# A change to a kernel

A Trainium2 kernel in raw Bass. Each change is traced through the code before it is run; then its result is given, and at the end why.

## The inputs

From the reference program:

~~~python
kernel_name = 'mk_perceiver_d2_seqx_r8_040a48'
~~~

The reference program's inputs, by name, type and shape:

~~~text
x: float32 [16, 64, 128]
ctx_1024: float32 [16, 1601, 128]
L0_xattn_wq: float32 [128, 128]
L0_xattn_bq: float32 [128]
L0_xattn_wk: float32 [128, 128]
L0_xattn_bk: float32 [128]
L0_xattn_wv: float32 [128, 128]
L0_xattn_bv: float32 [128]
L0_xattn_wo: float32 [128, 128]
L0_xattn_bo: float32 [128]
L0_attn_W_KQV: float32 [384, 128]
L0_attn_W_O: float32 [128, 128]
L0_ffn_router_w: float32 [8, 128]
L0_ffn_w1: float32 [128, 1024]
L0_ffn_w2: float32 [1024, 128]
L1_xattn_ln1_w: float32 [128]
L1_xattn_ln1_b: float32 [128]
L1_xattn_ln2_w: float32 [128]
L1_xattn_ln2_b: float32 [128]
L1_xattn_Wq: float32 [128, 1024]
L1_xattn_Wkv: float32 [128, 2048]
L1_xattn_Wo: float32 [1024, 128]
L1_attn_time_decay: float32 [16, 1]
L1_attn_time_first: float32 [16, 1]
L1_attn_time_mix: float32 [1, 1, 128]
L1_attn_Wk: float32 [128, 128]
L1_attn_Wv: float32 [128, 128]
L1_attn_Wr: float32 [128, 128]
L1_attn_Wo: float32 [128, 128]
L1_ffn_w1: float32 [128, 512]
L1_ffn_b1: float32 [512]
L1_ffn_w2: float32 [512, 128]
L1_ffn_b2: float32 [128]
~~~

## The kernel

This version passes the check below. Parts that the changes do not touch are left out, as marked.

~~~python
import math
from contextlib import ExitStack
import concourse.bass as bass
from concourse import mybir
ALU = mybir.AluOpType
ACT = mybir.ActivationFunctionType
AX_X = mybir.AxisListType.X
F32 = mybir.dt.float32
F32R = mybir.dt.float32r
U32 = mybir.dt.uint32
P = 128
D = 128
BATCH, SEQ, CTX = 16, 64, 1601
# ... lines 14 to 16 left out
PAIRS = HEADS // 2
QUAD = 4
# ... lines 19 to 35 left out
def quad_chunk(c, width):
    return slice(c * BANK, min((c + 1) * BANK, width))
# ... lines 38 to 43 left out
    def sem(name):
        made.append(nc.alloc_semaphore(tag + name, num=FIRST_SEMAPHORE + len(made)))
        return made[-1]
# ... lines 47 to 71 left out
def attend(nc, g, lay, ctx):
# ... lines 73 to 75 left out
    sem = semaphores_of_part(nc, ctx, tag)
# ... lines 77 to 87 left out
    maxima_of = (slice(places[0], places[1] + widths[1]), slice(places[2], places[3]), slice(places[3], score_end))
    exps_of = (slice(places[0], places[1] + widths[1]), slice(places[2], score_end))
    probs_of = (slice(0, starts[2]), slice(starts[2], keys))
    chunk_max = sb("chunk_max", [P, 2, len(maxima_of)])
    neg_max = sb("neg_max", [P, 2])
    sums = sb("sums", [P, 2, QUAD, len(exps_of)])
# ... lines 94 to 103 left out
    turned, high_done, low_done = sem("turned"), sem("high_done"), sem("low_done")
# ... lines 105 to 107 left out
    own.sb, own.sem, own.score_ps, own.turn_ps = sb, sem, score_ps, turn_ps
# ... lines 109 to 157 left out
    def _(pe):
# ... lines 159 to 166 left out
        def turn(k, kind, s, c):
            pair = k * SLOTS + s - 1
            first = kind == "first" and s == 1
            if c >= 2 or not first:
                pe.wait_ge(low_done, CHUNKS * pair + c - 1)
# ... lines 172 to 175 left out
        def weigh_values(k, i, part):
            e, q = DUOS * k + i, 4 * k + i // 2
            m, u = quad_of(i // 2)
            if part == 0:
                pe.wait_ge(low_done, (e + 1) * DUO * CHUNKS)
# ... lines 181 to 186 left out
        def body(k, kind):
            for s in range(SLOTS):
# ... lines 189 to 194 left out
                for c in range(CHUNKS):
                    if before and c % 2 == 0:
                        pe.wait_ge(exp_done, (pair - 1) * 2 + c // 2 + 1)
                    place, cols = slice(places[c], places[c] + widths[c]), slice(starts[c], starts[c] + widths[c])
# ... lines 199 to 235 left out
    def _(act):
# ... lines 237 to 259 left out
        def body(k, kind):
            for s in range(SLOTS):
# ... lines 262 to 271 left out
                for c, cols in enumerate(exps_of):
                    nc.scalar.activation(prob[s % 2][:, probs_of[c]], score_ps[:, cols], ACT.Exp, bias=neg_max[:, s % 2:s % 2 + 1],
                                         accum_out=sums[:, (s // QUAD) % 2, j, c:c + 1]).then_inc(exp_done, 1)
# ... lines 275 to 291 left out
    def _(dve):
# ... lines 293 to 295 left out
        def low_halves(k, s, c):
# ... lines 297 to 299 left out
            if c < 3:
                part = (slice(None), slice(4 * c, 4 * c + 4), slice(P * j, P * j + P))
                last = nc.vector.tensor_tensor(p_lo[u][part], turn_ps[c % 2][:].rearrange("p (t q) -> p t q", t=4), p_hi[u][part].bitcast(F32), ALU.subtract)
            else:
                part = (slice(0, TAIL), slice(12, 14), slice(P * j, P * j + P))
                last = nc.vector.tensor_tensor(p_lo[u][part], turn_ps[1][0:TAIL, 0:2 * P].rearrange("p (t q) -> p t q", t=2),
                                               p_hi[u][part].bitcast(F32), ALU.subtract)
            last.then_inc(low_done, 1)
        def denominators(q, par):
# ... lines 309 to 311 left out
            nc.vector.tensor_reduce(den[:], sums[:, par], AX_X, ALU.add).then_inc(den_done, 1)
# ... lines 313 to 407 left out
def cross_attention_0(nc, g, dram):
# ... lines 409 to 415 left out
    with ExitStack() as ctx:
        def sb(name, shape, dt=F32):
            return ctx.enter_context(nc.sbuf_tensor("a_" + name, shape, dt))
        sem = semaphores_of_part(nc, ctx, "a_")
# ... lines 420 to 588 left out
        def _(pe):
# ... lines 590 to 603 left out
            def side_product(side):
# ... lines 605 to 614 left out
                if what == "max":
# ... lines 616 to 619 left out
                    if i < 3 * QUAD:
                        c = i % 3
                        last = of_pair(bank[:], i // 3, slice(c * BANK, c * BANK + BANK))
                    else:
                        for j in range(QUAD):
                            last = of_pair(bank[:, 66 * j:66 * j + 66], j, slice(3 * BANK, CTX + 1))
# ... lines 626 to 826 left out
        def _(dve):
# ... lines 828 to 858 left out
            def take_keys(job):
# ... lines 860 to 864 left out
                nc.vector.scalar_tensor_tensor(k_lo[:, cols], scratch[:, 0:widths[c]], bk[:], k_hi[:, cols].bitcast(F32),
                                               ALU.add, ALU.subtract).then_inc(job_taken, 1)
            def high_queries(i):
                v, cols = i % GROUPS, slice(i // GROUPS * BANK, i // GROUPS * BANK + BANK)
                nc.vector.tensor_copy(q_st[:, v, cols].bitcast(F32R), q_raw[i % 2][:]).then_inc(q_high, 1)
            def low_queries(i):
                v, cols = i % GROUPS, slice(i // GROUPS * BANK, i // GROUPS * BANK + BANK)
                dve.wait_ge(q_high, i + 1)
                nc.vector.tensor_tensor(q_st[64:ONES_AT, v, cols], q_raw[i % 2][64:ONES_AT], q_st[64:ONES_AT, v, cols],
                                        ALU.subtract).then_inc(q_split, 1)
            def take_low_keys(b, c, bank):
                cols = quad_chunk(c, CTX)
                dve.wait_ge(k_high, CHUNKS * b + c + 1)
                nc.vector.scalar_tensor_tensor(k_lo[:, cols], bank[:, 0:widths[c]], bk[:], k_hi[:, cols].bitcast(F32),
                                               ALU.add, ALU.subtract).then_inc(first_low[b], 1)
            def normed_tokens(i):
                nc.vector.tensor_scalar(xn[:, i, :], g.x_tok[:, i, :], mean_var[:, i, 0:1], rstd[:, i:i + 1],
                                        ALU.subtract, ALU.mult).then_inc(xn_done, 1)
# ... lines 883 to 898 left out
            nc.vector.tensor_scalar(rstd[:], mean_var[:, :, 1], LN_EPS, None, ALU.add).then_inc(eps, 1)
# ... lines 900 to 932 left out
            nc.vector.tensor_tensor(g.rest_0[4][:], scratch[:, 0:D], g.rest_0[4][:], ALU.add).then_inc(wo_masked, 1)
# ... lines 934 to 948 left out
EXPERTS, FF_BLOCKS = 8, 4
# ... lines 950 to 960 left out
    sem = semaphores_of_part(nc, ctx, tag)
# ... lines 962 to 977 left out
def load_fold_weights(sp, g, dram, loaded):
    sp.dma_start(g.fold_raw[:, 0:PAIRS, :], dram.L1_xattn_Wq.rearrange("d (n k) -> d n k", k=P)).then_inc(loaded, 16)
    for i in range(2):
        blocks = slice(i * PAIRS, i * PAIRS + PAIRS)
        sp.dma_start(g.fold_raw[:, PAIRS:3 * PAIRS, :][:, blocks, :],
                     dram.L1_xattn_Wkv.rearrange("d (n k) -> d n k", k=P)[:, blocks, :]).then_inc(loaded, 16)
# ... lines 984 to 1002 left out
def rest_of_layer_0(nc, g, dram):
# ... lines 1004 to 1006 left out
    with ExitStack() as ctx:
# ... lines 1008 to 1011 left out
        sem = semaphores_of_part(nc, ctx, "b_")
# ... lines 1013 to 1083 left out
        def _(pool):
# ... lines 1085 to 1087 left out
            nc.gpsimd.tensor_tensor(g.x_tok[:, 0, :], g.x_tok[:, 0, :], bo[:], ALU.add).then_inc(biased, 1)
# ... lines 1089 to 1097 left out
            nc.gpsimd.tensor_tensor(g.x_tok[:, 1:TOK_TILES, :], g.x_tok[:, 1:TOK_TILES, :],
                                    bo[:].unsqueeze(1).broadcast_to([P, TOK_TILES - 1, D]), ALU.add).then_inc(biased, 1)
            for t in range(LAST + 1):
                a, b, c, e = tiles_at(t)
                if a is not None:
# ... lines 1103 to 1107 left out
                    nc.gpsimd.tensor_tensor(kq[:], rot1[:], rot2[:], ALU.add).then_inc(kq_done, 1)
# ... lines 1109 to 1118 left out
                if c is not None:
# ... lines 1120 to 1125 left out
                    nc.gpsimd.tensor_tensor(lat[c % 2][:], lat_w[:], ln2_b[:], ALU.add).then_inc(lat_done, 1)
# ... lines 1127 to 1129 left out
        def _(pe):
# ... lines 1131 to 1157 left out
            def fold(i):
# ... lines 1159 to 1163 left out
                half = slice(64 * (i % 2), 64 * (i % 2) + 64)
# ... lines 1165 to 1308 left out
        def _(sc_e):
# ... lines 1310 to 1321 left out
            def take_fold(i):
                heads = slice(i // 2 * 4 + i % 2, i // 2 * 4 + i % 2 + 3, 2)
# ... lines 1324 to 1391 left out
        def _(dve):
            tt, ts, stt, reduce = nc.vector.tensor_tensor, nc.vector.tensor_scalar, nc.vector.scalar_tensor_tensor, nc.vector.tensor_reduce
            cos, sin = (g.consts[:, col:col + SEQ].unsqueeze(1).broadcast_to([P, 4, SEQ]) for col in (C_COS, C_SIN))
            iota = g.consts[:, C_IOTA:C_IOTA + EXPERTS]
            def statistics(i, n, rows, gain, floor):
# ... lines 1397 to 1400 left out
                ts(eps[i][:], mean_var[i][:, 1:2], gain, floor, ALU.mult, ALU.add).then_inc(eps_done[i], 1)
            def normalise(i, n, out, rows, done):
                dve.wait_ge(rstd_done[i], n + 1)
                ts(out, rows, mean_var[i][:, 0:1], rstd[i][:], ALU.subtract, ALU.mult).then_inc(done, 1)
# ... lines 1405 to 1408 left out
            def add_input(a):
                dve.wait_ge(projected, a + 1)
                dve.wait_ge(biased, min(a + 1, 2))
                tt(x1[a % 2][:], x1_ps, g.x_tok[:, a, :], ALU.add).then_inc(x1_done, 1)
# ... lines 1413 to 1418 left out
            def take_fold(i):
                heads = slice(i // 2 * 4 + i % 2, i // 2 * 4 + i % 2 + 3, 2)
# ... lines 1421 to 1426 left out
            for t in range(LAST + 1):
# ... lines 1428 to 1431 left out
                if b is not None:
# ... lines 1433 to 1435 left out
                    tt(sc[:], s_ps[:].rearrange("p i (h k) -> p (i h) k", k=SEQ), top[:].unsqueeze(2).broadcast_to([P, HEADS, SEQ]),
                       ALU.subtract).then_inc(shifted, 1)
# ... lines 1438 to 1449 left out
                if c is not None:
                    n = c + 1
                    dve.wait_ge(raised, n)
                    ts(gate[:], gate[:], 1.0, None, ALU.add).then_inc(gate_1, 1)
# ... lines 1454 to 1459 left out
                    ts(total[:], best[:, 0:1], best[:, 1:2], 1e-20, ALU.add, ALU.add).then_inc(total_done, 1)
# ... lines 1461 to 1471 left out
                    tt(cw[:], cw[:], cw1[:], ALU.add).then_inc(cw_done, 1)
                if a is not None:
# ... lines 1474 to 1476 left out
                    tt(rot1[:], qk_ps[:, 0:256].rearrange("p (m q) -> p m q", q=SEQ), cos, ALU.mult).then_inc(rot1_done, 1)
                    tt(rot2[:], qk_ps[:, 256:512].rearrange("p (m q) -> p m q", q=SEQ), sin, ALU.mult).then_inc(rot2_done, 1)
# ... lines 1479 to 1483 left out
                    tt(v_bd[a % 2][:].rearrange("p g h n -> p (g h) n")[:, :, 0:16], v_ps.rearrange("p (m n) -> p m n", n=16),
# ... lines 1485 to 1492 left out
                    tt(k_bd[:], kq[:, 0:2, :].unsqueeze(2).broadcast_to([P, 2, 4, SEQ]),
                       scaled[:].unsqueeze(1).unsqueeze(3).broadcast_to([P, 2, 4, SEQ]), ALU.mult).then_inc(k_bd_done, 1)
                if b is not None:
# ... lines 1496 to 1498 left out
                    for i in range(2):
                        rows = slice(64 * i, 64 * i + 64)
                        pv = pv_ps[rows].rearrange("p (m r n) -> p m r n", r=2, n=18)[:, :, i, :]
                        nc.vector.reciprocal(rden[rows], pv[:, :, 16:18]).then_inc(rden_done, 1)
                    for i in range(2):
                        rows = slice(64 * i, 64 * i + 64)
                        pv = pv_ps[rows].rearrange("p (m r n) -> p m r n", r=2, n=18)[:, :, i, :]
                        dve.wait_ge(rden_done, 2 * b + i + 1)
                        tt(attn[rows].rearrange("p m (h n) -> p m h n", h=2), pv[:, :, 0:16].rearrange("p m (h n) -> p m h n", h=2),
                           rden[rows].unsqueeze(3).broadcast_to([SEQ, PAIRS, 2, E0]), ALU.mult).then_inc(attn_done, 1)
                if c is not None:
                    for i in range(EXPERTS):
                        bank, at = divmod(i, HALF)
                        if i == 0:
                            dve.wait_ge(cw_done, c + 1)
                        if at == 0:
                            dve.wait_ge(expert_done, 2 * c + bank + 1)
                        if i:
                            dve.wait_ge(mixed, EXPERTS * c + i)
                        stt(g.x_tok[:, c, :], h_ps[:, bank, P * at:P * at + P], cw[:, i:i + 1], (g.x_tok[:, c, :] if i else x2[c % 2][:]),
                            ALU.mult, ALU.add).then_inc(mixed, 1)
                    dve.wait_ge(mixed, EXPERTS * (c + 1))
                    statistics(2, c, g.x_tok[:, c, :], 1.0 + LN_EPS, LN_EPS * LN_EPS)
                if b is not None:
                    dve.wait_ge(attended, b + 1)
                    tt(x2[b % 2][:], x2_ps, x1[b % 2][:], ALU.add).then_inc(x2_done, 1)
                    dve.wait_ge(x2_done, b + 1)
                    statistics(1, b, x2[b % 2][:], 1.0, LN_EPS)
                if c is not None:
                    if c:
                        dve.wait_ge(latw_done, c)
                    normalise(2, c, xc[:], g.x_tok[:, c, :], xc_done)
                if t + 1 < TOK_TILES:
                    add_input(t + 1)
                if b is not None:
                    if b:
                        dve.wait_ge(xb_turned, b)
                    normalise(1, b, xb[:], x2[b % 2][:], xb_done)
                if t + 1 < TOK_TILES:
                    input_statistics(t + 1)
                if t == 0:
                    take_fold(1)
                if t == 1:
                    take_fold(7)
GROUPS = 4
DUET = TOK_TILES // GROUPS
def rest_of_layer_1(nc, g, dram, out):
    K_CEILING, K_EPS = math.exp(60.0), 1e-16
    TO_256TH, TO_QUARTER = 1.5 * 2.0 ** 15, 1.5 * 2.0 ** 21
    TO_FLOOR = 0.125 - 2.0 ** -9
    groups = range(GROUPS)
    last = GROUPS - 1
    WIDE = DUET * P
    SEQS = DUET * 2
    with ExitStack() as ctx:
        sb, _, bank, sem, sems = scope(nc, ctx, "d_")
        def each(name, shape):
            return [sb(f"{name}{n}", shape) for n in groups]
        ident = g.consts[:, C_IDENT:C_IDENT + P]
        raw, mix, decay_in, first_in, w1, b1, w2, b2 = g.rest_1
        w_mix, w_unmix, w_o = sb("w_mix", [P, 3, D]), sb("w_unmix", [P, 3, D]), sb("w_o", [P, D])
        unmix, decay, first, tiny = sb("unmix", [P, 1]), sb("decay", [P, 1]), sb("first", [P, 1]), sb("tiny", [P, 1])
        to_left, to_right, seen = sb("to_left", [P, 1]), sb("to_right", [P, 1]), sb("seen", [P, 1])
        decay_rows = sb("decay_rows", [P, 2 * SEQS, SEQ + 1])
        half = sb("half", [P, DUET])
        stats_a, spread_a, var_a, rstd_a, norm_a = (each("a" + n, shape) for n, shape in (
            ("stats", [P, DUET, 6]), ("spread", [P, DUET, 2]), ("var", [P, DUET]), ("rstd", [P, DUET]), ("norm", [P, DUET, D])))
        stats_b, spread_b, var_b, rstd_b, norm_b = (each("b" + n, shape) for n, shape in (
            ("stats", [P, DUET, 6]), ("spread", [P, DUET, 2]), ("var", [P, DUET]), ("rstd", [P, DUET]), ("norm", [P, DUET, D])))
        xp, kv, past = each("xp", [P, SEQS, SEQ + 1]), each("kv", [P, 2 * SEQS, SEQ + 1]), each("past", [P, 2 * SEQS, SEQ + 1])
        k_raw, gate, k_first = each("k_raw", [P, SEQS, SEQ]), each("gate", [P, SEQS, SEQ]), each("k_first", [P, SEQS, SEQ])
        top, low, rwkv = each("top", [P, SEQS, SEQ]), each("low", [P, SEQS, SEQ]), each("rwkv", [P, SEQS, SEQ])
        x5, xn_t, x6 = each("x5", [P, DUET, D]), each("xn_t", [P, WIDE]), each("x6", [P, DUET, D])
        h, left, rest, g_left, g_right, val = (each(n, [P, FF_BLOCKS, WIDE]) for n in (
            "h", "left", "rest", "g_left", "g_right", "val"))
        turn_ps, kr_ps, v_ps, proj_ps, turn2_ps, out_ps = (bank(n, [P, BANK], 1)[0] for n in (
            "turn_ps", "kr_ps", "v_ps", "proj_ps", "turn2_ps", "out_ps"))
        h_ps = bank("h_ps", [P, 2, WIDE], 2)
        s = Named()
        s.raw_turned, s.w_mixed, s.w_exp, s.constants, s.edges, s.unmixed, s.decay_done = sems(
            "raw_turned w_mixed w_exp constants edges unmixed decay_done")
        s.a_stats, s.a_spread, s.a_var, s.a_rstd, s.a_norm = sems("a_stats a_spread a_var a_rstd a_norm")
        s.b_stats, s.b_spread, s.b_var, s.b_rstd, s.b_norm = sems("b_stats b_spread b_var b_rstd b_norm")
        s.turned, s.xp_done, s.kr_done, s.v_done, s.k_exp, s.gated = sems("turned xp_done kr_done v_done k_exp gated")
        s.k_done, s.kv_done, s.k_first, s.past_done, s.top_done, s.low_done = sems("k_done kv_done k_first past_done top_done low_done")
        s.inverse, s.ratio, s.rwkv_done, s.projected, s.x5_done = sems("inverse ratio rwkv_done projected x5_done")
        s.turned2, s.xn_copied, s.hidden, s.h_done, s.h_rounded, s.left_done, s.rest_done = sems(
# ... lines 1586 to 1591 stand in the diff
        def seqs(ps, i):
            return ps[:, WIDE * i:WIDE * i + WIDE].rearrange("p (s q) -> p s q", s=SEQS)
        def flat(rows):
            return rows[:].rearrange("p m q -> p (m q)")
        out_rows = [ps[:, WIDE:WIDE + D] for ps in (out_ps, turn2_ps)]
        @block.sync
        def _(sp):
            for n in groups:
                sp.wait_ge(s.out_done, n + 1)
                for t in range(DUET):
                    sp.dma_start(out[2 * (DUET * n + t):2 * (DUET * n + t) + 2].rearrange("b s d -> (b s) d"), x6[n][:, t]).then_inc(s.stored, 16)
            sp.wait_ge(s.stored, 16 * TOK_TILES)
        @block.tensor
        def _(pe):
            def turn(n):
                pe.wait_ge(s.a_norm, n + 1)
                if n > 0:
                    pe.wait_ge(s.xp_done, n)
                for t in range(DUET):
                    tr = nc.tensor.transpose(turn_ps[:, P * t:P * t + P], norm_a[n][:, t], ident)
                tr.then_inc(s.turned, 1)
            def keys_gates_values(n):
                pe.wait_ge(s.xp_done, n + 1)
                now, before = xp[n][:, :, 1:SEQ + 1], xp[n][:, :, 0:SEQ]
                if n > 0:
                    pe.wait_ge(s.gated, n)
                for i, w in ((0, 0), (1, 2)):
                    nc.tensor.matmul(seqs(kr_ps, i), w_mix[:, w], now, start=True, stop=False)
                    mm = nc.tensor.matmul(seqs(kr_ps, i), w_unmix[:, w], before, start=False, stop=True)
                mm.then_inc(s.kr_done, 1)
                if n > 0:
                    pe.wait_ge(s.kv_done, n)
                nc.tensor.matmul(seqs(v_ps, 0), w_mix[:, 1], now, start=True, stop=False)
                nc.tensor.matmul(seqs(v_ps, 0), w_unmix[:, 1], before, start=False, stop=True).then_inc(s.v_done, 1)
            def project(n):
                pe.wait_ge(s.rwkv_done, n + 1)
                if n > 0:
                    pe.wait_ge(s.x5_done, n)
                for t in range(DUET):
                    mm = nc.tensor.matmul(proj_ps[:, P * t:P * t + P], flat(rwkv[n])[:, P * t:P * t + P], w_o[:], start=True, stop=True)
                mm.then_inc(s.projected, 1)
            def hide(n):
                pe.wait_ge(s.b_norm, n + 1)
                for t in range(DUET):
                    tr = nc.tensor.transpose(turn2_ps[:, P * t:P * t + P], norm_b[n][:, t], ident)
                tr.then_inc(s.turned2, 1)
                pe.wait_ge(s.xn_copied, n + 1)
                for m in range(FF_BLOCKS):
                    if m % 2 == 0 and n > 0:
                        pe.wait_ge(s.h_done, FF_BLOCKS * (n - 1) + m + 2)
                    mm = nc.tensor.matmul(h_ps[m // 2][:, m % 2], w1[:, P * m:P * m + P], xn_t[n][:], start=True, stop=True)
                    if m % 2 == 1:
                        mm.then_inc(s.hidden, 1)
            def sum_up(n):
                if n > 0:
                    pe.wait_ge(s.o_done, n)
                for i in range(2):
                    pe.wait_ge(s.val_rounded, 2 * n + i + 1)
                    for t in range(DUET):
                        for m in (2 * i, 2 * i + 1):
                            mm = nc.tensor.matmul(out_rows[t], val[n][:, m, P * t:P * t + P], w2[:, m], start=(m == 0),
                                                  stop=(m == FF_BLOCKS - 1))
                mm.then_inc(s.final, 1)
            for i in range(4):
                tr = nc.tensor.transpose(h_ps[0][:].rearrange("p m q -> p (m q)")[:, P * i:P * i + P], raw[:, i, :], ident)
            tr.then_inc(s.raw_turned, 1)
            pe.wait_ge(s.edges, 2 * GROUPS)
            turn(0)
            pe.wait_ge(s.w_mixed, 3)
            keys_gates_values(0)
            turn(1)
            keys_gates_values(1)
            turn(2)
            project(0)
            for n in groups:
                hide(n)
                if n < last:
                    project(n + 1)
                if n + 2 <= last:
                    keys_gates_values(n + 2)
                if n + 3 <= last:
                    turn(n + 3)
                sum_up(n)
        @block.scalar
        def _(act):
            def place(n):
                act.wait_ge(s.turned, n + 1)
                nc.scalar.activation(xp[n][:, :, 1:SEQ + 1], seqs(turn_ps, 0), ACT.Copy).then_inc(s.xp_done, 1)
            def keys_and_gates(n):
                act.wait_ge(s.kr_done, n + 1)
                nc.scalar.activation(k_raw[n][:], seqs(kr_ps, 0), ACT.Exp).then_inc(s.k_exp, 1)
                nc.scalar.activation(gate[n][:], seqs(kr_ps, 1), ACT.Tanh, scale=0.5).then_inc(s.gated, 1)
            def present(n):
                act.wait_ge(s.k_done, n + 1)
                nc.scalar.activation(k_first[n][:], kv[n][:, SEQS:2 * SEQS, 1:SEQ + 1], ACT.Identity, bias=tiny[:],
                                     scale=first[:]).then_inc(s.k_first, 1)
            def hidden_rows(n):
                act.wait_ge(s.turned2, n + 1)
                nc.scalar.activation(xn_t[n][:], turn2_ps[:, 0:WIDE], ACT.Copy).then_inc(s.xn_copied, 1)
                for m in range(FF_BLOCKS):
                    act.wait_ge(s.hidden, 2 * n + m // 2 + 1)
                    nc.scalar.activation(h[n][:, m], h_ps[m // 2][:, m % 2], ACT.Identity, bias=b1[:, m:m + 1]).then_inc(s.h_done, 1)
            def curve(n, i):
                blocks = slice(2 * i, 2 * i + 2)
                act.wait_ge(s.left_done, 2 * n + i + 1)
                nc.scalar.activation(g_left[n][:, blocks], left[n][:, blocks], ACT.Gelu, bias=to_left[:]).then_inc(s.gl_done, 1)
                nc.scalar.activation(g_right[n][:, blocks], left[n][:, blocks], ACT.Gelu, bias=to_right[:]).then_inc(s.gr_done, 1)
            act.wait_ge(s.raw_turned, 1)
            act.wait_ge(s.unmixed, 1)
            rows = h_ps[0][:].rearrange("p m q -> p (m q)")
            nc.scalar.activation(w_mix[:].rearrange("p m k -> p (m k)"), rows[:, 0:3 * D], ACT.Copy, scale=mix[:]).then_inc(s.w_mixed, 1)
            nc.scalar.activation(w_unmix[:].rearrange("p m k -> p (m k)"), rows[:, 0:3 * D], ACT.Copy, scale=unmix[:]).then_inc(s.w_mixed, 1)
            nc.scalar.activation(w_o[:], rows[:, 3 * D:4 * D], ACT.Copy, scale=0.5).then_inc(s.w_mixed, 1)
            place(0)
            nc.scalar.activation(decay[:], decay_in[:], ACT.Exp).then_inc(s.w_exp, 1)
            nc.scalar.activation(first[:], first_in[:], ACT.Exp).then_inc(s.w_exp, 1)
            act.wait_ge(s.w_exp, 2)
            nc.scalar.activation(decay[:], decay[:], ACT.Exp, scale=-1.0).then_inc(s.w_exp, 1)
            keys_and_gates(0)
            place(1)
            act.wait_ge(s.constants, 5)
            present(0)
            keys_and_gates(1)
            place(2)
            for n in groups:
                if n < last:
                    present(n + 1)
                nc.scalar.activation(seen[:], tiny[:], ACT.Gelu)
                hidden_rows(n)
                curve(n, 0)
                curve(n, 1)
                if n + 2 <= last:
                    nc.scalar.activation(seen[:], tiny[:], ACT.Exp)
                    keys_and_gates(n + 2)
                if n + 3 <= last:
                    place(n + 3)
        @block.gpsimd
        def _(pool):
            def root(n, spread, var, rstd, spread_done, var_done, rstd_done):
                pool.wait_ge(spread_done, n + 1)
                nc.gpsimd.tensor_scalar(var[n][:], spread[n][:, :, 1], LN_EPS, None, ALU.add).then_inc(var_done, 1)
                pool.wait_ge(var_done, n + 1)
                nc.gpsimd.tensor_tensor(rstd[n][:], var[n][:], half[:], ALU.pow).then_inc(rstd_done, 1)
            nc.gpsimd.tensor_scalar(unmix[:], mix[:], -1.0, 1.0, ALU.mult, ALU.add).then_inc(s.unmixed, 1)
            nc.gpsimd.memset(half[:], -0.5).then_inc(s.constants, 1)
            nc.gpsimd.memset(tiny[:], K_EPS).then_inc(s.constants, 1)
            nc.gpsimd.memset(to_left[:], -TO_QUARTER).then_inc(s.constants, 1)
            nc.gpsimd.memset(to_right[:], -TO_QUARTER + 0.25).then_inc(s.constants, 1)
            nc.gpsimd.memset(seen[:], 0.0).then_inc(s.constants, 1)
            pool.wait_ge(s.constants, 5)
            root(0, spread_a, var_a, rstd_a, s.a_spread, s.a_var, s.a_rstd)
            for n in groups:
                nc.gpsimd.memset(xp[n][:, :, 0:1], 0.0).then_inc(s.edges, 1)
# ... lines 1745 to 1755 stand in the diff
            def spread_of(n, rows, stats, spread, stats_done, spread_done):
                for t in range(DUET):
                    op = nc.vector.bn_stats(stats[n][:, t], rows[:, t])
                op.then_inc(stats_done, 1)
                dve.wait_ge(stats_done, n + 1)
                for t in range(DUET):
                    op = nc.vector.bn_aggr(spread[n][:, t], stats[n][:, t])
                op.then_inc(spread_done, 1)
            def normalise(n, rows, spread, rstd, norm, rstd_done, norm_done):
                dve.wait_ge(rstd_done, n + 1)
                for t in range(DUET):
                    op = ts(norm[n][:, t], rows[:, t], spread[n][:, t, 0:1], rstd[n][:, t:t + 1], ALU.subtract, ALU.mult)
                op.then_inc(norm_done, 1)
            def rows_in(n):
                return g.x_tok[:, DUET * n:DUET * n + DUET, :]
            def spread_in(n):
                spread_of(n, rows_in(n), stats_a, spread_a, s.a_stats, s.a_spread)
            def normalise_in(n):
                normalise(n, rows_in(n), spread_a, rstd_a, norm_a, s.a_rstd, s.a_norm)
            def products(n):
                keys = kv[n][:, SEQS:2 * SEQS, 1:SEQ + 1]
                dve.wait_ge(s.k_exp, n + 1)
                ts(keys, k_raw[n][:], K_CEILING, None, ALU.min).then_inc(s.k_done, 1)
                dve.wait_ge(s.v_done, n + 1)
                dve.wait_ge(s.k_done, n + 1)
                tt(kv[n][:, 0:SEQS, 1:SEQ + 1], keys, seqs(v_ps, 0), ALU.mult).then_inc(s.kv_done, 1)
            def decayed(n):
# ... lines 1783 to 1790 stand in the diff
                dve.wait_ge(s.top_done, n + 1)
                dve.wait_ge(s.gated, n + 1)
                stt(top[n][:], gate[n][:], 1.0, top[n][:], ALU.add, ALU.mult).then_inc(s.ratio, 1)
            def mixed(n):
                dve.wait_ge(s.inverse, n + 1)
                dve.wait_ge(s.ratio, n + 1)
                tt(rwkv[n][:], top[n][:], low[n][:], ALU.mult).then_inc(s.rwkv_done, 1)
            def residual(n):
                dve.wait_ge(s.projected, n + 1)
                tt(flat(x5[n]), proj_ps[:, 0:WIDE], rows_in(n).rearrange("p m q -> p (m q)"), ALU.add).then_inc(s.x5_done, 1)
                dve.wait_ge(s.x5_done, n + 1)
                spread_of(n, x5[n], stats_b, spread_b, s.b_stats, s.b_spread)
            def floors(n, i):
                blocks, k = slice(2 * i, 2 * i + 2), 2 * n + i + 1
                dve.wait_ge(s.h_done, FF_BLOCKS * n + 2 * i + 2)
# ... lines 1806 to 1813 stand in the diff
                dve.wait_ge(s.gr_done, k)
                tt(g_right[n][:, blocks], g_right[n][:, blocks], g_left[n][:, blocks], ALU.subtract).then_inc(s.slope_done, 1)
                dve.wait_ge(s.rest_done, k)
                dve.wait_ge(s.slope_done, k)
                stt(val[n][:, blocks], rest[n][:, blocks], -4.0, g_right[n][:, blocks], ALU.mult, ALU.mult).then_inc(s.rise_done, 1)
                dve.wait_ge(s.rise_done, k)
                tt(val[n][:, blocks], val[n][:, blocks], g_left[n][:, blocks], ALU.add).then_inc(s.val_done, 1)
                dve.wait_ge(s.val_done, k)
                ts(val[n][:, blocks], val[n][:, blocks], TO_256TH, TO_256TH, ALU.add, ALU.subtract).then_inc(s.val_rounded, 1)
            def outputs(n):
                dve.wait_ge(s.final, n + 1)
                for t in range(DUET):
                    op = tt(x6[n][:, t], out_rows[t], b2[:], ALU.add)
                op.then_inc(s.o_done, 1)
# ... lines 1828 to 1834 stand in the diff
            spread_in(2)
            spread_in(3)
            for n in groups[1:]:
                normalise_in(n)
            dve.wait_ge(s.edges, 2 * GROUPS)
            products(0)
            dve.wait_ge(s.decay_done, 1)
            decayed(0)
            mixed(0)
            for n in groups:
                residual(n)
                if n < last:
                    products(n + 1)
                if n > 0:
                    outputs(n - 1)
                normalise(n, x5[n], spread_b, rstd_b, norm_b, s.b_rstd, s.b_norm)
                if n < last:
                    decayed(n + 1)
                floors(n, 0)
                if n < last:
                    mixed(n + 1)
                floors(n, 1)
                lines(n, 0)
                lines(n, 1)
            outputs(last)
def cross_attention_1(nc, g, dram):
    LAT = FULL + 1
    KEYS = CTX + SEQ
    lay = Named()
    lay.tag, lay.keys, lay.norm_cols, lay.last_output = "c_", KEYS, BANK, True
    lay.tiles = [(P if t < FULL else TAIL, P * t) for t in range(FULL + 1)] + [(SEQ, CTX)]
    xt = [("x_t", c) for c in range(CHUNKS)]
    half = [None] * 3 + [("norm",)] + [None] * 5 + [xt[0], xt[1], ("norm",), xt[2], None, xt[3], None]
    lay.jobs = [half[:7] + [("out",)] + half[8:], half]
    with ExitStack() as ctx:
        t = Named()
        def allocate(own):
            sb, sem = own.sb, own.sem
            lay.own = own
            t.ctx = sb("ctx", [P, FULL + 1, D])
            t.stats = sb("stats", [P, FULL + 1, 6])
            t.mean_var = sb("mean_var", [P, FULL + 1, 2])
            t.rstd, t.shift, t.half = (sb(n, [P, FULL + 1]) for n in ("rstd", "shift", "half"))
            t.weight, t.bias = sb("ln_w", [P, D]), sb("ln_b", [P, D])
            t.xn = sb("xn", [P, LAT + 1, D])
            t.v_hi = [sb(f"v_hi{m}", [P, LAT + 1, D], F32R) for m in range(2)]
            t.v_lo = [sb(f"v_lo{m}", [P, LAT + 1, D], F32R) for m in range(2)]
            t.x_hi = [sb(f"x_hi{m}", [P, KEYS + 1], F32R) for m in range(2)]
            t.x_lo = [sb(f"x_lo{m}", [P, KEYS + 1], F32R) for m in range(2)]
            t.q_raw = sb("q_raw", [P, HEADS * SEQ])
            t.q_hi = [sb(f"q_hi{m}", [P, HEADS * SEQ], F32R) for m in range(2)]
            t.q_lo = [sb(f"q_lo{m}", [P, HEADS * SEQ], F32R) for m in range(2)]
            t.u_t = sb("u_t", [P, HEADS, 2, SEQ])
            t.ones, t.ones_r = sb("ones", [P, P]), sb("ones_r", [P, P], F32R)
            t.rden_hi, t.rden_lo = sb("rden_hi", [P, QUAD], F32R), sb("rden_lo", [P, QUAD])
            t.diag_hi, t.diag_lo = sb("diag_hi", [P, QUAD, P], F32R), sb("diag_lo", [P, QUAD, P], F32R)
            t.rden_split = sem("rden_split")
            t.waits, t.pool_waits, t.loaded, t.ctx_loaded, t.q_loaded, t.set_up, t.stat = (sem(n) for n in ("waits", "pool_waits", "loaded", "ctx_loaded", "q_loaded", "set_up", "stat"))
            t.aggr, t.eps, t.rstd_done, t.shift_done, t.centred = (sem(n) for n in ("aggr", "eps", "rstd_done", "shift_done", "centred"))
            t.weighted, t.xn_done, t.q_split, t.pads_set, t.weights_loaded = (sem(n) for n in ("weighted", "xn_done", "q_split", "pads_set", "weights_loaded"))
            t.v_high, t.v_split = sem("v_high"), sem("v_split")
        lay.allocate = allocate
        def load_ctx(sp, b):
            sp.dma_start(t.ctx[:, 0:FULL, :],
                         dram.ctx[bass.ds(b, 1), 0:FULL * P, :].rearrange("o (p t) d -> p (o t) d", t=FULL)).then_inc(t.ctx_loaded, 16)
            sp.dma_start(t.ctx[0:TAIL, FULL, :],
                         dram.ctx[bass.ds(b, 1), FULL * P:CTX, :].rearrange("o p d -> p (o d)")).then_inc(t.ctx_loaded, 16)
        def load_q(sp, b):
            sp.dma_start(t.q_raw[:], dram.q1[bass.ds(b, 1)].rearrange("o p n -> p (o n)")).then_inc(t.q_loaded, 16)
        def sync_start(sp):
            load_ctx(sp, 0)
            load_q(sp, 0)
            sp.dma_start(t.weight[:], dram.L1_xattn_ln1_w.partition_broadcast(P)).then_inc(t.loaded, 16)
            sp.dma_start(t.bias[:], dram.L1_xattn_ln1_b.partition_broadcast(P)).then_inc(t.loaded, 16)
            sp.wait_ge(t.q_split, 2)
            load_q(sp, 1)
            sp.wait_ge(t.xn_done, CHUNKS)
            load_ctx(sp, 1)
            load_rest_1(sp, g, dram, t.weights_loaded)
        def sync_body(sp, k, kind):
# ... lines 1915 to 1922 left out
        def split_queries(pool, b, m):
# ... lines 1924 to 1926 left out
            nc.gpsimd.tensor_tensor(t.q_lo[m][:], t.q_raw[:], t.q_hi[m][:].bitcast(F32), ALU.subtract).then_inc(t.q_split, 1)
# ... lines 1928 to 1932 left out
        def normed_rows(eng, ops, b, m, first, waits):
            wait_apart(eng, t.shift_done, b + 1, waits)
            for i in range(FULL + 1):
                rows = lay.tiles[i][0]
                ops.tensor_scalar(t.ctx[0:rows, i, :], t.ctx[0:rows, i, :], t.rstd[0:rows, i:i + 1], t.shift[0:rows, i:i + 1],
                                  ALU.mult, ALU.add).then_inc(t.centred, 1)
            for c in range(CHUNKS):
                n = 4 if c < 3 else 1
                rows, tiles = (P if c < 3 else TAIL), slice(4 * c, 4 * c + n)
# ... lines 1942 to 1949 left out
                ops.tensor_tensor(t.xn[0:rows, tiles, :], t.ctx[0:rows, tiles, :], bias, ALU.add).then_inc(t.xn_done, 1)
        def split_rows(eng, ops, b, m, first, waits):
# ... lines 1952 to 1954 left out
            for c in range(CHUNKS):
                for rows, tiles in (((P, slice(4 * c, 4 * c + 4)),) if c < 3 else ((TAIL, slice(FULL, FULL + 1)), (SEQ, slice(LAT, LAT + 1)))):
                    last = ops.tensor_copy(t.v_hi[m][0:rows, tiles, :], t.xn[0:rows, tiles, :])
                last.then_inc(t.v_high, 1)
            for c in range(CHUNKS):
                eng.wait_ge(t.v_high, CHUNKS * b + c + 1)
                for rows, tiles in (((P, slice(4 * c, 4 * c + 4)),) if c < 3 else ((TAIL, slice(FULL, FULL + 1)), (SEQ, slice(LAT, LAT + 1)))):
                    last = ops.tensor_tensor(t.v_lo[m][0:rows, tiles, :], t.xn[0:rows, tiles, :], t.v_hi[m][0:rows, tiles, :].bitcast(F32), ALU.subtract)
# ... lines 1963 to 2017 left out
        def split_diag(pool, q, rden, ident, diag_done):
# ... lines 2019 to 2021 left out
            nc.gpsimd.tensor_tensor(t.rden_lo[:], rden[:], t.rden_hi[:].bitcast(F32), ALU.subtract).then_inc(t.rden_split, 1)
# ... lines 2023 to 2032 left out
        def score_passes(m, u, j):
            cols = slice(P * (QUAD * u + j), P * (QUAD * u + j) + P)
# ... lines 2035 to 2041 left out
        def x_low(dve, c, b, m):
            cols = quad_chunk(c, KEYS)
            dve.wait_ge(lay.own.half_taken, CHUNKS * b + c + 1)
            nc.vector.tensor_tensor(t.x_lo[m][:, cols], lay.own.scratch[:, 0:cols.stop - cols.start], t.x_hi[m][:, cols].bitcast(F32),
                                    ALU.subtract).then_inc(lay.own.scratch_free, 1)
        def add_output(dve, tile):
            row = g.x_tok[:, bass.ds(tile, 1), :].rearrange("p o d -> p (o d)")
            nc.vector.tensor_tensor(row, lay.own.scratch[:, 0:D], row, ALU.add).then_inc(lay.own.scratch_free, 1)
# ... lines 2050 to 2061 left out
        def means(dve, b, tiles):
# ... lines 2063 to 2066 left out
            if tiles[-1] == FULL:
# ... lines 2068 to 2070 left out
                nc.vector.tensor_scalar(t.rstd[:], t.mean_var[:, :, 1], LN_EPS, None, ALU.add).then_inc(t.eps, 1)
# ... lines 2072 to 2195 left out
~~~

## The check

Each version is built for the chip and then run in the instruction-level simulator with its race detector on. The run must end, and the outputs must be finite and agree with the reference within bounds. A version can fail by a data race, a semaphore race, a deadlock, NaN or inf, wrong values, a read of memory that it has not written, or a refusal by the build. The simulator fills memory that was never written with NaN and refuses most reads of bytes that still belong to an earlier tile.

## Change 1, to the kernel above

~~~diff
--- before.py
+++ after.py
@@ -1586,6 +1586,7 @@
             "turned2 xn_copied hidden h_done h_rounded left_done rest_done")
         s.gl_done, s.gr_done, s.slope_done, s.rise_done, s.val_done, s.val_rounded = sems(
             "gl_done gr_done slope_done rise_done val_done val_rounded")
+        s.floored = sem("floored")
         s.final, s.o_done, s.o_rounded, s.out_done, s.stored = sems("final o_done o_rounded out_done stored")
         ctx.enter_context(nc.allow_non_contiguous_dma(reason="small vectors and permuted weights"))
         block = ctx.enter_context(nc.Block())
@@ -1745,11 +1746,31 @@
                 nc.gpsimd.memset(kv[n][:, :, 0:1], 0.0).then_inc(s.edges, 1)
             for n in groups[1:]:
                 root(n, spread_a, var_a, rstd_a, s.a_spread, s.a_var, s.a_rstd)
+            def present_keys(n):
+                pool.wait_ge(s.past_done, n + 1)
+                pool.wait_ge(s.k_first, n + 1)
+                nc.gpsimd.tensor_tensor(low[n][:], k_first[n][:], past[n][:, SEQS:2 * SEQS, 0:SEQ], ALU.add).then_inc(s.low_done, 1)
+            def rests(n, i):
+                blocks = slice(2 * i, 2 * i + 2)
+                pool.wait_ge(s.left_done, 2 * n + i + 1)
+                nc.gpsimd.tensor_scalar(rest[n][:, blocks], left[n][:, blocks], TO_QUARTER, None, ALU.subtract).then_inc(s.floored, 1)
+                pool.wait_ge(s.floored, 2 * n + i + 1)
+                nc.gpsimd.tensor_tensor(rest[n][:, blocks], rest[n][:, blocks], h[n][:, blocks], ALU.subtract).then_inc(s.rest_done, 1)
+            def sums(n):
+                pool.wait_ge(s.o_rounded, n + 1)
+                nc.gpsimd.tensor_tensor(x6[n][:], x6[n][:], x5[n][:], ALU.add).then_inc(s.out_done, 1)
             pool.wait_ge(s.w_exp, 3)
             nc.gpsimd.tensor_scalar(decay_rows[:], g.consts[:, C_SEQSTART:C_SEQSTART + SEQ + 1].unsqueeze(1).broadcast_to([P, 2 * SEQS, SEQ + 1]),
                                     decay[:], None, ALU.mult).then_inc(s.decay_done, 1)
+            present_keys(0)
             for n in groups:
                 root(n, spread_b, var_b, rstd_b, s.b_spread, s.b_var, s.b_rstd)
+                if n > 0:
+                    sums(n - 1)
+                if n < last:
+                    present_keys(n + 1)
+                rests(n, 0)
+                rests(n, 1)
         @block.vector
         def _(dve):
             tt, ts, stt = nc.vector.tensor_tensor, nc.vector.tensor_scalar, nc.vector.scalar_tensor_tensor
@@ -1783,8 +1804,6 @@
                 dve.wait_ge(s.kv_done, n + 1)
                 nc.vector.tensor_tensor_scan(flat(past[n]), flat(decay_rows), flat(kv[n]), 0.0, ALU.mult, ALU.add).then_inc(s.past_done, 1)
                 dve.wait_ge(s.past_done, n + 1)
-                dve.wait_ge(s.k_first, n + 1)
-                tt(low[n][:], k_first[n][:], past[n][:, SEQS:2 * SEQS, 0:SEQ], ALU.add).then_inc(s.low_done, 1)
                 stt(top[n][:], kv[n][:, 0:SEQS, 1:SEQ + 1], first[:], past[n][:, 0:SEQS, 0:SEQ], ALU.mult, ALU.add).then_inc(s.top_done, 1)
                 dve.wait_ge(s.low_done, n + 1)
                 nc.vector.reciprocal(low[n][:], low[n][:]).then_inc(s.inverse, 1)
@@ -1806,8 +1825,6 @@
                 ts(h[n][:, blocks], h[n][:, blocks], TO_256TH, TO_256TH, ALU.add, ALU.subtract).then_inc(s.h_rounded, 1)
                 dve.wait_ge(s.h_rounded, k)
                 ts(left[n][:, blocks], h[n][:, blocks], TO_FLOOR, TO_QUARTER, ALU.subtract, ALU.add).then_inc(s.left_done, 1)
-                dve.wait_ge(s.left_done, k)
-                stt(rest[n][:, blocks], left[n][:, blocks], TO_QUARTER, h[n][:, blocks], ALU.subtract, ALU.subtract).then_inc(s.rest_done, 1)
             def lines(n, i):
                 blocks, k = slice(2 * i, 2 * i + 2), 2 * n + i + 1
                 dve.wait_ge(s.gl_done, k)
@@ -1828,7 +1845,8 @@
                 dve.wait_ge(s.o_done, n + 1)
                 ts(x6[n][:], x6[n][:], TO_256TH, TO_256TH, ALU.add, ALU.subtract).then_inc(s.o_rounded, 1)
                 dve.wait_ge(s.o_rounded, n + 1)
-                tt(x6[n][:], x6[n][:], x5[n][:], ALU.add).then_inc(s.out_done, 1)
+                if n == last:
+                    tt(x6[n][:], x6[n][:], x5[n][:], ALU.add).then_inc(s.out_done, 1)
             spread_in(0)
             spread_in(1)
             normalise_in(0)
~~~

### Trace

1. Hunks in order.
   - A new semaphore `s.floored`.
   - Pool gains `present_keys` (reads `k_first`, `past`; writes `low`; increments `low_done`), `rests` (reads `left`, `h`; writes `rest`; increments `floored`, `rest_done`) and `sums` (reads `x6`, `x5`; writes `x6`; increments `out_done`), plus their calls.
   - `decayed` loses the `k_first` wait and the `low` add.
   - `floors` loses the `left_done` wait and the `rest` instruction.
   - `outputs` keeps its last add only for `n == last`.
   - No buffer, shape or PSUM bank is added.

2. Semaphore space and legality. Part d holds 7+5+5+6+6+5+7+6+5 = 52 semaphores, now 53, of the 256 on the core, of which some are reserved. `FIRST_SEMAPHORE` and the body of `scope` are left out. `sem` is unpacked from `scope` on a printed line. The new Pool instructions are `tensor_tensor` add and subtract and `tensor_scalar` with one scalar and `None`, forms that Pool already uses here. Does any touch PSUM, which Pool cannot reach? `low`, `k_first`, `past`, `left`, `h`, `rest`, `x5` and `x6` all come from `each`, built on `sb` like the others in that list. The PSUM readers (`out_rows[t]` in `outputs`, `proj_ps` in `residual`) remain on Vector.

3. `present_keys(n)`, operands. `past[n]` is written by the scan with `s.past_done`, and Pool waits for n+1. `k_first[n]` is written by ScalarE in `present(n)` with `s.k_first`, and Pool waits for n+1. `low[n]` is first written here, and Vector's reciprocal follows `dve.wait_ge(s.low_done, n + 1)`. Only Pool increments `low_done`, once per group. The reader of `low` in `mixed` waits for `inverse`. Each group has its own buffers, so no earlier reader of `low[n]` exists.

4. Removed wait `dve.wait_ge(s.k_first, n + 1)`. It stood before the `top` instruction, which takes `first[:]` as a per-partition scalar. ScalarE writes `first` with the second `w_exp` increment. Does anything else order that write before Vector reads it? ScalarE waits `w_exp` 2 before the third activation; Pool waits `s.w_exp, 3` before `decay_rows` and increments `decay_done`; Vector waits `s.decay_done, 1` before `decayed(0)`. The chain covers all four groups. The other input, `kv`, has the retained `kv_done` wait, and `past` the retained `past_done` wait.

5. `rests(n, i)`. Vector writes `h` (`h_rounded`), waits for k, then writes `left` (`left_done`). Pool waits `left_done` 2n+i+1, so both are complete. For n=0 the values are 1, 2; for n=2 they are 5, 6; for n=3 they are 7, 8. Pool then writes `rest` with `floored` and waits for the same number before rewriting in place. Only Pool increments `floored`. Each step is elementwise on the same partitions, and the wait also covers what the Trainium skill's GPSIMD reference warns of between cores.

6. Removed `dve.wait_ge(s.left_done, k)`. After it Vector ran only the deleted instruction. The next Vector accesses are `mixed` or the other half of `h`, neither reading `left`. ScalarE's `curve` has its own `left_done` wait. `lines` keeps `dve.wait_ge(s.rest_done, k)` before reading `rest`.

7. Arithmetic. Before: `(left - TO_QUARTER) - h` in one fp32 instruction. Now: the same two fp32 operations through fp32 memory. The first difference is a difference of close values on a quarter grid, so storing it loses nothing. The `low` and `x6` adds are the same fp32 additions as before.

8. `sums(n)`. It waits `o_rounded` n+1, which Vector increments after rewriting `x6[n]`. `x5[n]` was written before `x5_done`, which Vector waited for in `residual(n)` long before. Nothing on Vector touches `x6[n]` afterwards for n<3. The store waits `out_done` n+1.

9. `out_done` now has two incrementing engines: Pool for groups 0, 1, 2 and Vector for 3. Could Vector's increment meet the wait for 3? Vector's final add follows `o_rounded` 4, after `final` 4, after `val_rounded` 8, after `lines(3, 1)`, which waits `rest_done` 8. Pool issues `rests(3, *)` after `sums(2)` in trip n=3. Does the later completion imply the earlier one? The GPSIMD reference says each core starts its share of N+1 only after finishing its share of N, and an instruction completes when all eight are done. So `rest_done` 8 implies `sums(2)` is complete on every core. The fourth increment is therefore always last.

10. Deadlock at start. Pool waits `w_exp` 3 and writes `decay_rows`; `present_keys(0)` waits `past_done` 1 and `k_first` 1. Vector runs `products(0)`, passes `decay_done`, scans, and waits `low_done` 1. ScalarE's `present(0)` needs `k_done` 1 from `products(0)` and `constants` 5. All are reachable. Pool's group-1 to 3 `root` calls need `a_spread` 4, given before Vector's `products(0)`.

11. Trip n=0. Vector: `residual(0)` gives `b_spread` 1, `products(1)` gives `k_done` 2, then it waits `b_rstd` 1. Pool does `root(0)`, then `present_keys(1)` waits `past_done` 2 and `k_first` 2. Vector's `decayed(1)` scans before waiting `low_done` 2; ScalarE runs `present(1)` first in its loop. `floors(0,0)` and `floors(0,1)` then give `left_done` 1 and 2 to `rests`, in Pool's order.

12. Trip n=1. Pool: `root(1)`, `sums(0)` on `o_rounded` 1, `present_keys(2)`. Vector: `residual(1)`, `products(2)`, `outputs(0)`, `normalise` on `b_rstd` 2, `decayed(2)`. Would `sums(0)` block `root(1)`? It comes after it. `outputs(0)` needs `final` 1, from trip-0 `val_rounded` 2. `k_first` 3 needs ScalarE's `present(2)`, whose predecessors (`curve(0,1)`, `keys_and_gates(2)`, `place(3)`) depend only on trip-0 work and `kr_done` 3. TensorE issues that product before `sum_up(0)`. Trip 2 has the same shape.

13. Trip n=3. Pool: `root(3)`, `sums(2)` on `o_rounded` 3, `rests(3,0)`, `rests(3,1)`. Vector runs `outputs(2)` before `normalise(3)`, floors and lines, then `outputs(3)`. No wait points backwards.

14. Weighing. The riskiest new accesses are the shared `out_done` count and Vector's read of `first` without the `k_first` wait. The first is closed by `dve.wait_ge(s.rest_done, k)` with Pool's order, the second by `dve.wait_ge(s.decay_done, 1)`. No fault remains on the printed lines; the residual risk is a stricter treatment of two engines counting one semaphore. The forecast is a pass.

Verdict before the run: it passes the check (chance of passing: 90 in 100).

### Result

The version passed the check. It also gave the right result on a Trainium2 chip.

## Why change 1 passed

A near version was refused by the build:

~~~text
ValueError: I-24656: Engine Pool is invalid for TensorScalarPtr instruction. Must be DVE. A scalar_tensor_tensor runs only on the Vector engine (DVE), and the compiler refuses the program. Use nc.vector.scalar_tensor_tensor
  line 2192, in build: rest_of_layer_1(nc, g, dram, out)
  line 1728, in rest_of_layer_1: @block.gpsimd
  line 1770, in _: rests(n, 0)
  line 1755, in rests: nc.gpsimd.scalar_tensor_tensor(rest[n][:, blocks], left[n][:, blocks], TO_QUARTER, h[n][:, blocks],
~~~

From that version to this one:

~~~diff
--- before.py
+++ after.py
@@ -1587,4 +1587,5 @@
         s.gl_done, s.gr_done, s.slope_done, s.rise_done, s.val_done, s.val_rounded = sems(
             "gl_done gr_done slope_done rise_done val_done val_rounded")
+        s.floored = sem("floored")
         s.final, s.o_done, s.o_rounded, s.out_done, s.stored = sems("final o_done o_rounded out_done stored")
         ctx.enter_context(nc.allow_non_contiguous_dma(reason="small vectors and permuted weights"))
@@ -1753,6 +1754,7 @@
                 blocks = slice(2 * i, 2 * i + 2)
                 pool.wait_ge(s.left_done, 2 * n + i + 1)
-                nc.gpsimd.scalar_tensor_tensor(rest[n][:, blocks], left[n][:, blocks], TO_QUARTER, h[n][:, blocks],
-                                               ALU.subtract, ALU.subtract).then_inc(s.rest_done, 1)
+                nc.gpsimd.tensor_scalar(rest[n][:, blocks], left[n][:, blocks], TO_QUARTER, None, ALU.subtract).then_inc(s.floored, 1)
+                pool.wait_ge(s.floored, 2 * n + i + 1)
+                nc.gpsimd.tensor_tensor(rest[n][:, blocks], rest[n][:, blocks], h[n][:, blocks], ALU.subtract).then_inc(s.rest_done, 1)
             def sums(n):
                 pool.wait_ge(s.o_rounded, n + 1)
~~~

The place where this move could most easily have broken is the remainder. On Vector it was one fused `stt(rest[n][:, blocks], left[n][:, blocks], TO_QUARTER, h[n][:, blocks], ALU.subtract, ALU.subtract)`. The near version kept that form as `nc.gpsimd.scalar_tensor_tensor` in `rests`. The build refused it at `rests(n, 0)`: "Engine Pool is invalid for TensorScalarPtr instruction. Must be DVE." That rule comes from the message.

This version uses two forms that Pool accepts: `nc.gpsimd.tensor_scalar(..., TO_QUARTER, None, ALU.subtract)` and `nc.gpsimd.tensor_tensor(..., ALU.subtract)`. The split adds a read of `rest` that Pool has just written. `pool.wait_ge(s.floored, 2 * n + i + 1)` orders it, and only `rests` increments `floored`, so the counts are 1 to 8. The inputs are covered by `pool.wait_ge(s.left_done, 2 * n + i + 1)`, because `left` is written only after `h_rounded`. Vector's reader keeps `dve.wait_ge(s.rest_done, k)`.

The other exposed spot is `out_done`, now raised by Pool for groups 0 to 2 and by Vector for group 3. Vector's last increment follows `rest_done` 8, which Pool issues after `sums(2)`. The GPSIMD reference says each core finishes its share of one instruction before starting the next, so the third increment precedes the fourth.

The trace in hindsight. The forecast was right. Step 2 decided it by checking that each added Pool instruction is a `tensor_tensor` or a one-scalar `tensor_scalar`; it never considered the fused form that the near version shows to be illegal. Step 5 closed the wait between the two halves.

Step 6 is false in "The next Vector accesses are `mixed` or the other half of `h`": after `floors(n, 1)` comes `lines(n, 0)`. That call reads `rest` under its own `rest_done` wait and does not read `left`, so the conclusion stands.

The semaphore count of 52, now 53, and the `rests` values 1, 2, 5, 6, 7, 8 recount correctly. Semaphore space rested partly on left-out lines; the build settles it. The pass settles the open doubt whether the checker accepts two engines raising `out_done` in this order.

To carry over. When a fused Vector instruction moves to Pool, check that Pool accepts that instruction form. If it is split in two, check that a semaphore wait orders the second half's read of what the first half wrote.
